# Two transformer layers with attention, modulation and top-two mixture-of-experts feed-forward

A Trainium2 kernel in Tile, and a series of changes to it. Each change is traced through the code, then its result is given.

The kernel takes 32 sequences as 16 chunks of 512 tokens through two layers, which makes 32 chunk passes of 16 steps each. One Python loop over `t` issues the work of every engine by hand: score, value and projection matmuls on PE, copies and exponentials on Activation, elementwise work on DVE and Pool, and loads and stores on SP. Except for the last chunk, tokens are routed to experts in groups of chunks: their rows are scattered to DRAM, a group's expert batches run at steps planned from `starts` to `done`, and the results are gathered back and added to `xs`. The last chunk runs through all experts densely, in the steps from `D0`. Within a step the `early` list runs before the `behind_` list and that before the `late` list; Tile adds the waits for data and for tile slots, so every slot must be given up by work that stands ahead in the engines' orders.

## The inputs

The reference program's inputs, by name, type and shape:

~~~text
L0_attn_x: float32 [32, 256, 128]
L0_attn_Wq: float32 [128, 128]
L0_attn_bq: float32 [128]
L0_attn_Wk: float32 [128, 128]
L0_attn_bk: float32 [128]
L0_attn_Wv: float32 [128, 128]
L0_attn_bv: float32 [128]
L0_attn_Wo: float32 [128, 128]
L0_attn_bo: float32 [128]
L0_attn_slopes: float32 [16]
L0_ffn_router_weight: float32 [128, 16]
L0_ffn_gate_up_proj: float32 [16, 128, 128]
L0_ffn_gate_up_proj_bias: float32 [16, 128]
L0_ffn_down_proj: float32 [16, 64, 128]
L0_ffn_down_proj_bias: float32 [16, 128]
L0_c: float32 [32, 128]
L0_wmod: float32 [128, 768]
L1_attn_W_query: float32 [16, 128, 8]
L1_attn_W_key: float32 [16, 128, 8]
L1_attn_W_val: float32 [16, 128, 8]
L1_attn_W_out: float32 [16, 8, 128]
L1_ffn_router_w: float32 [16, 128]
L1_ffn_Wg: float32 [16, 128, 64]
L1_ffn_Wu: float32 [16, 128, 64]
L1_ffn_Wd: float32 [16, 64, 128]
L1_ffn_Sg: float32 [128, 256]
L1_ffn_Su: float32 [128, 256]
L1_ffn_Sd: float32 [256, 128]
L1_ffn_shared_gate_w: float32 [128, 1]
L1_c: float32 [32, 128]
L1_wmod: float32 [128, 768]
~~~

## The kernel

This version passes the check below. Parts that the changes do not touch are left out, as marked.

~~~python
import math
from contextlib import ExitStack
import concourse.bass as bass
import concourse.tile as tile
from concourse import mybir
from concourse.masks import make_identity
from concourse._compat import with_exitstack
F32 = mybir.dt.float32
U32 = mybir.dt.uint32
I32 = mybir.dt.int32
AF = mybir.ActivationFunctionType
ALU = mybir.AluOpType
AX = mybir.AxisListType
PSUM = bass.MemoryType.PSUM
B, S, D = 32, 256, 128
H, HD = 16, 8
E, FI, FS = 16, 64, 256
EPS = 1e-5
P = 128
CB = 2
CT = CB * S
NT = CT // P
NCHUNK = B // CB
NQ = S // P
G, J, R = 2, 8, 16
ST, A, W = 4, 2, 32
R_ROW, R_COL = HD, HD + 1
NPAIR = E // 2
ALPHA, LIMIT = 1.702, 7.0
CHUNKS = 2 * NCHUNK
GROUPS = ((0, 8), (8, 16), (16, 23), (23, 28), (28, 31))
LAST = CHUNKS - 1
class Group:
    def __init__(self, k):
        self.k = k
        self.first, self.end = GROUPS[k]
        self.l = self.first // NCHUNK
        self.tokens = (self.end - self.first) * CT
        self.stride = self.tokens + P
        self.rows = E * self.stride + P
        self.tiles = 2 * self.tokens // P + E
        self.batches = self.tiles // NT
HR = D + 1
H_W = D
TILES = 2 * 8 * CT // P + E
V_BQ, V_BK, V_SQ, V_SK, V_KONE, V_QONE, V_BO, V_BG, V_BU, V_SG = 0, 2, 4, 6, 8, 9, 10, 11, 19, 27
NVEC = 28
# ... lines 48 to 80 left out
):
# ... lines 82 to 84 left out
    const = ctx.enter_context(tc.tile_pool(name="const", bufs=1))
    work = ctx.enter_context(tc.tile_pool(name="work", bufs=2))
    once = ctx.enter_context(tc.tile_pool(name="once", bufs=1))
    small = ctx.enter_context(tc.tile_pool(name="small", bufs=2))
    expp = ctx.enter_context(tc.tile_pool(name="expp", bufs=4))
    psc = ctx.enter_context(tc.tile_pool(name="psc", bufs=1, space=PSUM))
    ppv = ctx.enter_context(tc.tile_pool(name="ppv", bufs=1, space=PSUM))
    mm = ctx.enter_context(tc.tile_pool(name="pmm", bufs=1, space=PSUM))
    pe_ = ctx.enter_context(tc.tile_pool(name="pex", bufs=1, space=PSUM))
    dram = ctx.enter_context(tc.tile_pool(name="dram", bufs=1, space=bass.MemoryType.DRAM))
    groups = [Group(k) for k in range(len(GROUPS))]
    hs = [dram.tile([g.rows, HR], F32, tag=f"hs{g.k}", name=f"hs{g.k}") for g in groups]
    ys = [dram.tile([P * g.tiles, D], F32, tag=f"ys{g.k}", name=f"ys{g.k}") for g in groups]
    rows = [dram.tile([B, 7 * D], F32, tag=f"rows{l}", name=f"rows{l}") for l in range(2)]
    bgt = dram.tile([E, 2, FI], F32, tag="bgt", name="bgt")
    ctx.enter_context(
        tc.manual_schedule(engines={et.PE, et.Activation, et.DVE, et.Pool, et.SP})
    )
    early, behind_, late = {}, {}, {}
    def plan(at, where_, f, *args):
        where_.setdefault(at, []).append((f, args))
    def place_for(name, shape):
        return const.tile(shape, F32, tag=name, name=name)
    def loaded(name, src, shape, eng=None):
        t = place_for(name, shape)
        (eng or nc.sync).dma_start(t, src)
        return t
    def loaded_at(step, name, src, shape):
        t = place_for(name, shape)
        plan(step, early, nc.sync.dma_start, t, src)
        return t
    def x_rows(c):
        return x[c * CB : (c + 1) * CB].rearrange("b (t p) f -> p (b t) f", p=P)
    wms_ = once.tile([P, E, 2 * FI], F32, tag="wgu", name="wms").rearrange("p e n -> p (e n)")
# ... lines 119 to 131 left out
    bvc = loaded_at(-9, "bvc", bv.rearrange("(p n) -> p n", n=1), [P, 1])
    plan(-8, early, nc.sync.dma_start, wms[0][:, 2 * D :], wmod0[:, 2 * D :])
    wr = [loaded_at(-5, "wr0", wr0, [P, E])]
    plan(-4, early, nc.sync.dma_start, cts[1], cT1)
    plan(-3, early, nc.sync.dma_start, wms[1], wmod1)
    wq.append(loaded_at(40, "wq1", wq1, [P, G * P]))
    wk.append(loaded_at(41, "wk1", wk1, [P, G * P]))
    wv.append(loaded_at(42, "wv1", wv1, [P, D]))
    wo.append(loaded_at(43, "wo1", wo1, [P, D]))
    wr1g = place_for("wr1g", [P, E + 1])
    plan(44, early, nc.sync.dma_start, wr1g[:, :E], wr1)
    wr.append(wr1g)
    sg = loaded_at(45, "sg1", sg1, [P, FS])
    su = loaded_at(46, "su1", su1, [P, FS])
    sd = loaded_at(47, "sd1", sd1, [P, 2, D])
    ident = const.tile([P, P], F32, tag="ident", name="ident")
    make_identity(nc, ident)
    mhalf = const.tile([P, NT], F32, tag="mhalf", name="mhalf")
    nc.gpsimd.memset(mhalf, -0.5)
    pos = once.tile([P, NT, FI], F32, tag="s", name="pos").rearrange("p q n -> p (q n)")
    nc.gpsimd.iota(pos, [[1, S]], base=0, channel_multiplier=0, allow_small_or_imprecise_dtypes=True)
    iota_e = const.tile([P, NT, E], F32, tag="iota_e", name="iota_e")
    vaug = [
        const.tile([P, NT, G * ST, A, W], F32, tag=f"vaug{i}", name=f"vaug{i}") for i in range(2)
    ]
    mpad = [const.tile([P, G, NQ, J, R], F32, tag=f"mpad{i}", name=f"mpad{i}") for i in range(2)]
    bqs = const.tile([P, G], F32, tag="bqs", name="bqs")
    masks = const.tile([P, A], F32, tag="masks", name="masks")
    kones = const.tile([P, A], F32, tag="kones", name="kones")
    chosen = const.tile([P, NCHUNK, NT, 2], F32, tag="chosen", name="chosen")
    rowed = const.tile([P, NCHUNK, 2, NT], F32, tag="rowed", name="rowed")
    kadd = const.tile([P, G, S], F32, tag="kadd", name="kadd")
    ones = const.tile([P, P], F32, tag="ones", name="ones")
    part = const.tile([P, 1], F32, tag="part", name="part")
    below = const.tile([P, P], F32, tag="below", name="below")
    ebase = {
        s_: const.tile([P, NT, E], F32, tag=f"ebase{s_}", name=f"ebase{s_}")
        for s_ in sorted({g.stride for g in groups})
    }
    empty = const.tile([P, HR], F32, tag="empty", name="empty")
    tile0 = const.tile([E, TILES], F32, tag="tile0", name="tile0")
    upto = const.tile([E, E], F32, tag="upto", name="upto")
    aT = const.tile([FI + 1, NT, P], F32, tag="aT", name="aT")
# ... lines 175 to 188 left out
    def constants_2():
        for i in range(2):
            nc.gpsimd.memset(vaug[i], 0.0)
            for a in range(A):
                nc.gpsimd.memset(vaug[i][:, :, :, a, a * R + HD : a * R + HD + 1], 1.0)
# ... lines 194 to 209 left out
    def apart(ins, group, kept):
        tc.declare_no_dep(ins.ins, group=group, reason="rows of their own")
        tc.add_to_no_dep_group(group, ins.ins)
        kept.append(ins.ins)
    def behind(ins, kept):
        for k in kept:
            tc.add_manual_dep(
# ... lines 217 to 221 left out
    def per_seq(t, i):
        return t[:, i * S : (i + 1) * S]
    def of_seq(t):
        return t.rearrange("p (i n) d -> p i n d", i=CB)
    def wide_row(r):
        return r.unsqueeze(2).to_broadcast([P, CB, NT // CB, D])
    def where(C):
        return divmod(C, NCHUNK)
    def group_of(C):
        return next((g for g in groups if g.first <= C < g.end), None)
# ... lines 232 to 234 left out
    def unit(t):
        b, w = divmod(t, 4)
        C, w2 = divmod(b, CB * G)
        return C, w2 // G, w2 % G, w // 2, w % 2
    NU = CHUNKS * CB * G * 4
    AHEAD = 10
    other_homes = []
    def bank(n, name):
        return pe_.tile([P, CT], F32, tag=f"e{n}", name=name)
    def single(name):
        if other_homes:
            return bank(other_homes.pop(0), name)
        return mm.tile([P, CT], F32, tag="mm", name=name)
    mods, acts = {}, {}
    def condition(l):
        sig = small.tile([P, B], F32, tag="sig", name=f"sig{l}")
        nc.scalar.activation(sig, cts[l], AF.Tanh, scale=0.5)
        nc.vector.tensor_scalar(sig, sig, 0.5, 0.5, ALU.mult, ALU.add)
        acts[l] = small.tile([P, B], F32, tag="silu", name=f"silu{l}")
        nc.vector.tensor_tensor(acts[l], cts[l], sig, ALU.mult)
# ... lines 255 to 263 left out
    def keep_columns(l, p):
        mods[l] = const.tile([P, 2, B], F32, tag=f"mod{l}", name=f"mod{l}")
        nc.vector.tensor_copy(mods[l].rearrange("p k b -> p (k b)"), p[:, : 2 * B])
        nc.vector.tensor_scalar(mods[l][:, 1, :], mods[l][:, 1, :], 1.0, None, ALU.add)
    def mod_rows(l):
        def pe(p):
            nc.tensor.matmul(p[:B, : 4 * D], acts[l], wms[l][:, 2 * D : 6 * D], start=True, stop=True)
        def others(p):
            r = once.tile([P, NT, P], F32, tag="xT", name=f"r{l}")[:B]
            nc.vector.tensor_copy(r.rearrange("p k d -> p (k d)"), p[:B, : 4 * D])
            nc.vector.tensor_scalar(r[:, 2, :], r[:, 2, :], 1.0, None, ALU.add)
            t = work.tile([P, NT, D], F32, tag="yw", bufs=3, name=f"sgn{l}")[:B]
# ... lines 276 to 288 left out
    def bias_row():
        w = once.tile([P, NT, FI], F32, tag="a", name="wide")
        def before():
            nc.vector.tensor_copy(w[:, 0, :B], bvc.to_broadcast([P, B]))
            nc.vector.tensor_copy(w[:, 1, :B], vec[:, V_BO : V_BO + 1].to_broadcast([P, B]))
        def pe(p):
            nc.tensor.matmul(p[:B, :D], w[:, 0, :B], wo[0], start=True, stop=False)
            nc.tensor.matmul(p[:B, :D], w[:, 1, :B], ident, start=False, stop=True)
        def others(p):
            b_ = once.tile([P, NT, FI], F32, tag="g1", name="bop")[:B].rearrange("p q n -> p (q n)")
            nc.vector.tensor_copy(b_[:, :D], p[:B, :D])
            bo_row.append(b_[:, :D])
        return before, ("bop", pe, others)
    def expert_biases():
        def pe(p):
            nc.tensor.transpose(p[: 2 * NPAIR, :P], vec[:, V_BG : V_BG + 2 * NPAIR], ident)
        def others(p):
            b_ = once.tile([P, NT, FI], F32, tag="s", name="bts")[: 2 * NPAIR]
# ... lines 307 to 315 left out
    def stats(C, ab, n):
        l, c = where(C)
        u = f"_{ab}{C}"
        if n == 0:
            st = small.tile([P, NT, 6], F32, tag=f"st{ab}", name=f"st{u}")
            mv = small.tile([P, NT, 2], F32, tag=f"mv{ab}", name=f"mv{u}")
# ... lines 322 to 326 left out
        if n == 1:
            ve = small.tile([P, NT], F32, tag=f"ve{ab}", name=f"ve{u}")
            nc.vector.tensor_scalar(ve, mv[:, :, 1], EPS, None, ALU.add)
            sts[C, ab] = ve, mv
    def power(C, ab):
        ve, mv = sts[C, ab]
        rstd = small.tile([P, NT], F32, tag=f"rstd{ab}", name=f"rstd_{ab}{C}")
        nc.gpsimd.tensor_tensor(rstd, ve, mhalf, ALU.pow)
        sts[C, ab] = rstd, mv
    def offset(C, ab):
        rstd, mv = sts[C, ab]
        off = small.tile([P, NT], F32, tag=f"off{ab}", name=f"off_{ab}{C}")
        nc.vector.scalar_tensor_tensor(off, mv[:, :, 0], -1.0, rstd, ALU.mult, ALU.mult)
        sts[C, ab] = off, rstd
    def norm(C, ab, n):
        l, c = where(C)
        u = f"_{ab}{C}"
        if n == 0:
            xns[C, ab] = once.tile([P, NT, D], F32, tag=f"xn{ab}", name=f"xn{u}")
# ... lines 346 to 354 left out
    def turned(xn, u):
        p = single(f"xnT{u}")
        for t in range(NT):
            nc.tensor.transpose(p[:, t * P : (t + 1) * P], xn(t), ident)
        return p
    def turn_a(C):
        ps["ta", C] = turned(lambda t: xns[C, "a"][:, t, :], f"_a{C}")
    def mod_a(C):
        l, c = where(C)
        hTs[C] = once.tile([P, CT], F32, tag="hT", name=f"hT_a{C}")
# ... lines 365 to 373 left out
    def fetch_rows(C):
        l, c = where(C)
        bcs[C] = work.tile([P, CB, 3, D], F32, tag="bc", name=f"bc_{C}")
# ... lines 377 to 380 left out
        if l == 0:
            gbs[C] = once.tile([P, CB, D], F32, tag="gb", name=f"gb_{C}")
# ... lines 383 to 385 left out
    def add_bias(C):
        l, c = where(C)
        if l == 0:
            nc.vector.tensor_tensor(
                of_seq(xs[c]), of_seq(xs[c]), wide_row(gbs[C]), ALU.add
            )
    def gate_wo(C):
        l, c = where(C)
        wogs[C] = once.tile([P, CB, D], F32, tag="wog", name=f"wog_{C}")
        nc.gpsimd.tensor_tensor(
            wogs[C], wo[l].unsqueeze(1).to_broadcast([P, CB, D]), bcs[C][:, :, 0, :], ALU.mult
        )
    def h_rows(C):
        xn = xns[C, "b"]
        nc.gpsimd.tensor_tensor(of_seq(xn), of_seq(xn), wide_row(bcs[C][:, :, 2, :]), ALU.mult)
        hrows[C] = work.tile([P, NT, 2, HR], F32, tag="hrow", name=f"hrow_{C}")
# ... lines 402 to 407 left out
    def h_twice(C):
        if C == LAST:
            return
        nc.scalar.copy(hrows[C][:, :, 1, :D], hrows[C][:, :, 0, :D])
    def turn_b(C):
        ps["tb", C] = turned(lambda t: hrows[C][:, t, 0, :D], f"_b{C}")
    def keep_h(C):
        hTs[C, "b"] = (
            once.tile([P, CT], F32, tag="kr", name=f"hT_b{C}")
            if C == LAST - 1
            else work.tile([P, CT], F32, tag="hTb", name=f"hT_b{C}")
        )
        nc.scalar.copy(hTs[C, "b"], ps["tb", C])
    def logits(C):
        l, c = where(C)
        lp = mm.tile([P, NT, E + l], F32, tag="mm", name=f"lp_{C}")
# ... lines 424 to 428 left out
    def route(C):
        if C != LAST:
            next(routes[C])
    everyone = []
    def router(lp, C):
        l, c = where(C)
        u = f"_{C}"
        val = small.tile([P, NT, E], F32, tag="val", name=f"val{u}")
        m8 = small.tile([P, NT, 8], F32, tag="m8", name=f"m8{u}")
        i8 = small.tile([P, NT, 8], U32, tag="i8", name=f"i8{u}")
        ix = chosen[:, c]
        def two(t):
            nc.vector.max(m8[:, t, :], val[:, t, :])
            nc.vector.max_index(i8[:, t, :], m8[:, t, :], val[:, t, :])
        if l == 0:
# ... lines 444 to 451 left out
            d = small.tile([P, NT, 2], F32, tag="d", name=f"d{u}")
# ... lines 453 to 455 left out
            top = small.tile([P, NT, 2], F32, tag="top", name=f"top{u}")
            nc.scalar.activation(top, d, AF.Exp)
        else:
            lg = small.tile([P, NT, E + 1], F32, tag="lg", name=f"lg{u}")
            nc.vector.tensor_copy(lg, lp)
            yield
            mx = small.tile([P, NT, 1], F32, tag="mx", name=f"mx{u}")
            nc.vector.tensor_reduce(mx[:, :, 0], lg[:, :, :E], AX.X, ALU.max)
            df = small.tile([P, NT, E], F32, tag="df", name=f"df{u}")
            nc.vector.tensor_tensor(df, lg[:, :, :E], mx.to_broadcast([P, NT, E]), ALU.subtract)
            ex = small.tile([P, NT, E], F32, tag="exr", name=f"exr{u}")
            nc.scalar.activation(ex, df, AF.Exp)
            zt = small.tile([P, NT, 1], F32, tag="zt", name=f"zt{u}")
            nc.scalar.activation(zt, lg[:, :, E : E + 1], AF.Tanh, scale=0.5)
            yield
            zts[C] = small.tile([P, NT, 1], F32, tag="z", bufs=4, name=f"z{u}")
            nc.vector.tensor_scalar(zts[C], zt, 1.0, 0.25, ALU.add, ALU.mult)
            sm = small.tile([P, NT, 1], F32, tag="sm", name=f"sm{u}")
# ... lines 474 to 484 left out
        rs = small.tile([P, NT, 1], F32, tag="rs", name=f"rs{u}")
# ... lines 486 to 490 left out
        oh = small.tile([P, 2, NT, E], F32, tag="oh", name=f"oh{u}")
# ... lines 492 to 496 left out
        both = small.tile([P, NT, E], F32, tag="both", name=f"both{u}")
        if C == LAST:
            every = small.tile([P, NT, E], F32, tag="at", name=f"every{u}")
# ... lines 500 to 511 left out
        cnt = small.tile([P, NT + 1, E], F32, tag="cnt", bufs=3, name=f"cnt{u}")
# ... lines 513 to 521 left out
    def rank(C):
        if C == LAST:
            return
        rk = mm.tile([P, NT, E], F32, tag="mm", name=f"rk_{C}")
# ... lines 526 to 529 left out
    def slot_1(C):
        if C == LAST:
            return
        at = small.tile([P, NT, E], F32, tag="at", name=f"at_{C}")
        nc.vector.tensor_tensor(at, ps["rk", C], ebase[group_of(C).stride], ALU.add)
        oh, _ = places[C]
        nc.gpsimd.tensor_tensor(oh, oh, at.unsqueeze(1).to_broadcast([P, 2, NT, E]), ALU.mult)
    def slot_2(C):
# ... lines 538 to 543 left out
        slots[C] = small.tile([P, 2, NT], U32, tag="slot", name=f"slot_{C}")
# ... lines 545 to 559 left out
    def gate_rows(C, tag="yg"):
        l, c = where(C)
        gr = once.tile([P, CB, D], F32, tag=tag, name=f"yg{C}")
        nc.sync.dma_start(
            gr, rows[l][c * CB : (c + 1) * CB, 5 * D : 6 * D].partition_broadcast(P)
        )
        return gr
    shifts, gslots = {}, {}
    def y_slots(X):
        if X >= NCHUNK:
            find_slots(X - NCHUNK)
    def find_slots(C):
        l, c = where(C)
        oh = small.tile([P, 2, NT, E], F32, tag="oh2", bufs=1, name=f"oh2_{C}")
# ... lines 574 to 586 left out
        sh = small.tile([P, 2, NT], F32, tag="sh", name=f"sh_{C}")
        nc.vector.tensor_reduce(sh, oh, AX.X, ALU.add)
        gslots[C] = small.tile([P, 2, NT], U32, tag="gslot", name=f"gslot_{C}")
        nc.vector.tensor_tensor(gslots[C], sh, rowed[:, c], ALU.add)
    def gather(C, n):
        g = group_of(C)
        k, t = divmod(n, NT)
        if n == 0:
            yts[C] = work.tile([P, NT, D], F32, tag="y", name=f"yt{C}")
# ... lines 596 to 604 left out
    def y_gate(C):
        yts[C] = yts[C], gate_rows(C)
    def y_added(C):
        l, c = where(C)
        y, gr = yts[C]
        nc.vector.tensor_tensor(of_seq(y), of_seq(y), wide_row(gr), ALU.mult)
        nc.vector.tensor_tensor(xs[c], y, xs[c], ALU.add)
# ... lines 612 to 621 left out
    def y_add(X):
        if X >= NCHUNK:
            y_added(X - NCHUNK)
    def proj_q(C, g):
        l, c = where(C)
        ps["q", C, g] = single(f"qp_{C}_{g}")
        nc.tensor.matmul(
            ps["q", C, g], wq[l][:, g * P : (g + 1) * P], hTs[C], start=True, stop=True
        )
    def keep_q(C, g):
        l, c = where(C)
        if g == 0:
            qas[C] = work.tile([P, G, CT], F32, tag="qa", name=f"qa_{C}")
# ... lines 635 to 639 left out
    def proj_k(C, g):
        l, c = where(C)
        ps["k", C, g] = single(f"kp_{C}_{g}")
        nc.tensor.matmul(
            ps["k", C, g], wk[l][:, g * P : (g + 1) * P], hTs[C], start=True, stop=True
        )
# ... lines 646 to 654 left out
    def keep_k(C, g):
        l, c = where(C)
        if g == 0:
            kas[C] = work.tile([P, A, G, CT], F32, tag="ka", name=f"ka_{C}")
# ... lines 659 to 662 left out
        krs[C, g] = once.tile([P, CT], F32, tag="kr", name=f"kr_{C}_{g}")
# ... lines 664 to 669 left out
    def keep_k2(C, g):
        if where(C)[0] == 0:
            mask_k(C, g, krs[C, g])
    def proj_v(C):
        l, c = where(C)
        vp = mm.tile([P, NT, D], F32, tag="mm", name=f"vp_{C}")
# ... lines 676 to 680 left out
    def keep_v(C):
        for a in range(A):
            nc.scalar.copy(
                vaug[C % 2][:, :, :, a, a * R : a * R + HD],
                ps["v", C].rearrange("p t (g a d) -> p t g a d", a=A, d=HD)[:, :, :, a, :],
            )
    def copy_pv(C, i):
        cus[C, i] = once.tile([P, G, S], F32, tag="cu", name=f"cu_{C}_{i}")
        nc.scalar.copy(cus[C, i], pvs[C, i])
    def turn_pv(C, i):
        tp = mm.tile([P, NQ * G * J, R], F32, tag="mm", name=f"tp_{C}_{i}")
# ... lines 692 to 700 left out
    def divide(C, i):
        tp = ps["tp", C, i]
        rec = small.tile([P, NQ * G * J, 1], F32, tag="rec", name=f"rec_{C}_{i}")
        nc.vector.reciprocal(rec, tp[:, :, HD : HD + 1])
        cx = once.tile([P, NQ * G * J, HD], F32, tag="cx", name=f"cx_{C}_{i}")
# ... lines 706 to 715 left out
    def keep_ctx(C, i):
        if i == 0:
            ctxs[C] = once.tile([P, CT], F32, tag="ctxT", name=f"ctxT_{C}")
        nc.scalar.copy(per_seq(ctxs[C], i), ps["c", C, i][:, :S])
    def proj_o(C):
        ps["y", C] = mm.tile([P, NT, D], F32, tag="mm", name=f"y_{C}")
# ... lines 722 to 729 left out
    def add_o(C):
        l, c = where(C)
        nc.vector.tensor_tensor(xs[c], ps["y", C], xs[c], ALU.add)
# ... lines 733 to 742 left out
    def shift_q(C, i):
        q2 = work.tile([P, G, S], F32, tag="q2", name=f"q2_{C}_{i}")
# ... lines 745 to 804 left out
    def do(t, what, dc, *rest):
        C = t // 16 + dc
        if 0 <= C < CHUNKS:
            what(C, *rest)
    def pair(kind, name):
        return psc.tile([P, 2, NQ * S], F32, tag=f"sc{kind}", name=name)
    def maxima_parts(t, kind=1):
        C, i, s, a, half = unit(t)
        sc = pair(kind, f"s1_{t}")
        todo = []
        for n in range(NQ):
            for jj in range(2):
                r = slice((2 * half + jj) * W, (2 * half + jj + 1) * W)
# ... lines 818 to 825 left out
        def after():
            to = mpad[i][:, s, :, 4 * half + a : 4 * half + a + 3 : 2, R_ROW]
            nc.vector.tensor_reduce(
                to.rearrange("p n j -> p j n"),
                sc.rearrange("p j (n s) -> p j n s", n=NQ),
                AX.X,
                ALU.max,
# ... lines 833 to 835 left out
    def weigh_parts(t):
        C, i, s, a, half = unit(t)
        half = 1 - half
        sc = pair(0, f"s2_{t}")
        todo = []
        for n in range(NQ):
            for jj in range(2):
                r = slice((2 * half + jj) * W, (2 * half + jj + 1) * W)
# ... lines 844 to 851 left out
        def after():
            ex = expp.tile([P, 2, NQ * S], F32, tag="ex", name=f"ex_{t}")
            nc.scalar.activation(ex, sc, AF.Exp)
            exs[t] = ex
        return todo, after
    def values(t, n):
        C, i, s, a, _ = unit(t)
        if s == 0 and a == 0 and n == 0:
            pvs[C, i] = ppv.tile([P, G, S], F32, tag="pv", name=f"pv_{C}_{i}")
        for j in range(ST):
            ex = exs[t if j < 2 else t - 1]
            nc.tensor.matmul(
                pvs[C, i][j * W : (j + 1) * W, s, :],
                vaug[C % 2][:, i * NQ + n, s * ST + j, a, :],
                ex[:, j % 2, n * S : (n + 1) * S],
                start=(a == 0 and n == 0),
                stop=(a == 1 and n == NQ - 1),
            )
    def held(t, engine, top):
        return nc.values_load_multi_w_load_instructions(
            t,
            engines=[engine],
            min_val=0,
            max_val=top,
            skip_runtime_bounds_check_because="made on the chip from counts of tokens, within these bounds for any counts",
        )[1]
    weights = {}
    def fetch_weights(l):
        wgu = once.tile([P, E, 2 * FI], F32, tag="wgu", name=f"wgu{l}")
        wdd = once.tile([FI + 1, E, D], F32, tag="wdd", name=f"wdd{l}")
        for n, w in enumerate(((wg0, wu0), (wg1, wu1))[l]):
            nc.sync.dma_start(
                wgu[:, :, n * FI : (n + 1) * FI], w.rearrange("p (e i) -> p e i", e=E)
# ... lines 885 to 896 left out
    def table_jobs(g):
        k = g.k
        tn = g.tiles
        begins = once.tile([1, E], I32, tag="begins", name=f"begins{k}")
        nn = once.tile([E, 1], F32, tag="nn", name=f"nn{k}")
        nt = once.tile([E, 1], F32, tag="nt", name=f"nt{k}")
        end = once.tile([E, 1], F32, tag="end", name=f"end{k}")
        rest = once.tile([E, 1], F32, tag="rest", name=f"rest{k}")
        used = once.tile([E, TILES], F32, tag="used", name=f"used{k}")
        shift = once.tile([E, 1], F32, tag="shift1", name=f"shift_{k}")
        wide_shift = once.tile([E, P], F32, tag="wshift", name=f"wshift{k}")
        row = once.tile([1, TILES], F32, tag="row", name=f"row{k}")
        table = small.tile([1, 2, TILES], I32, tag="table", name=f"table{k}")
        def count(p):
            last = cnts[g.end - 1][:, NT, :]
            nc.tensor.matmul(p[:E, 0:1], last, ones[:, 0:1], start=True, stop=True)
            nc.tensor.matmul(p[:1, P : P + E], ones[:, 0:1], last, start=True, stop=True)
# ... lines 914 to 924 left out
        def add_up(p):
            nc.tensor.matmul(p[:E, 0:1], upto, nt, start=True, stop=True)
        def added_up(p):
            nc.vector.tensor_copy(end, p[:E, 0:1])
            nc.vector.tensor_scalar(rest, nt, -1.0, float(g.stride), ALU.mult, ALU.add)
            nc.vector.tensor_scalar(used[:, :tn], tile0[:, :tn], end, None, ALU.is_ge)
            nc.vector.tensor_tensor(shift, end, nt, ALU.subtract)
            nc.vector.tensor_scalar(wide_shift, ones[:E, :], shift, None, ALU.mult)
        def look_up(p):
            nc.tensor.matmul(p[:1, 0:tn], ones[:E, 0:1], used[:, :tn], start=True, stop=True)
            nc.tensor.matmul(p[:1, tn : 2 * tn], rest, used[:, :tn], start=True, stop=True)
            nc.tensor.matmul(
                p[:, 2 * tn : 2 * tn + E], wide_shift, ident[:E, :E], start=True, stop=True
            )
        def looked_up(p):
# ... lines 940 to 947 left out
            shifts[k] = small.tile([P, E], F32, tag="shift", bufs=3, name=f"shift{k}")
            nc.vector.tensor_tensor(
                shifts[k], p[:, 2 * tn : 2 * tn + E], ebase[g.stride][:, 0, :], ALU.subtract
            )
        return [
# ... lines 953 to 955 left out
        ]
    hl, es, bgs, xTs, gus, acs, yps, yws, pst, mids = {}, {}, {}, {}, {}, {}, {}, {}, {}, {}
    def load(g, b):
        k = g.k
        if g is groups[-1] and b % 9 < 4:
            t = expp.tile([P, 2, NQ * S], F32, tag="ex", name=f"hl{k}_{b}")
            hl[k, b] = t.rearrange("p j n -> p (j n)")[:, : NT * HR].rearrange("p (q n) -> p q n", q=NT)
        else:
            hl[k, b] = work.tile([P, NT, HR], F32, tag="hl", bufs=5, name=f"hl{k}_{b}")
        for q, v in enumerate(held(tables[k][:, 1, b * NT : (b + 1) * NT], et.SP, g.rows - P)):
            ins = nc.sync.dma_start(hl[k, b][:, q, :], hs[k][bass.ds(v, P), :])
            if b == 0 and q == 0:
                behind(ins, scattered[k])
    def load_bias(g, b):
        k = g.k
        if g.l == 0:
            bgs[k, b] = once.tile([1, NT, 2 * FI], F32, tag="bg", name=f"bg{k}_{b}")
            flat = bgt.rearrange("e n i -> (e n i)").rearrange("(o f) -> o f", o=1)
            for q, v in enumerate(held(tables[k][:, 0, b * NT : (b + 1) * NT], et.SP, (E - 1) * P)):
                nc.sync.dma_start(bgs[k, b][:, q, :], flat[:, bass.ds(v, P)])
    def turn(g, b):
        k = g.k
        es[k, b] = held(tables[k][:, 0, b * NT : (b + 1) * NT], et.PE, (E - 1) * P)
        p = bank("a", f"t{k}_{b}").rearrange("p (q n) -> p q n", q=NT)
        for q in range(NT):
            nc.tensor.transpose(p[:, q, :], hl[k, b][:, q, :D], ident)
        pst[k, b] = p
    def keep_turned(g, b):
        k = g.k
        xTs[k, b] = once.tile([P, NT, P], F32, tag="xT", name=f"xT{k}_{b}")
        nc.scalar.copy(xTs[k, b], pst[k, b])
    def up(g, b):
        k = g.k
        p = bank("b" if g is groups[-1] else "a", f"gu{k}_{b}")
        gus[k, b] = p.rearrange("p (q n) -> p q n", q=NT)
        if g.l == 0:
            nc.tensor.matmul(
                p, ones[:1, :], bgs[k, b].rearrange("o q n -> o (q n)"), start=True, stop=False
            )
        for q in range(NT):
            nc.tensor.matmul(
                gus[k, b][:, q, :],
                xTs[k, b][:, q, :],
                weights[g.l][0][:, bass.ds(es[k, b][q], P)],
                start=(g.l == 1),
                stop=(g.l == 1 or q == NT - 1),
            )
    def act_1(g, b):
        k = g.k
        gate, upv = gus[k, b][:, :, :FI], gus[k, b][:, :, FI:]
        s = once.tile([P, NT, FI], F32, tag="s", name=f"s{k}_{b}")
        a_ = once.tile([P, NT, FI], F32, tag="a", name=f"a{k}_{b}")
        acs[k, b] = a_
        if g.l == 0:
            g1 = once.tile([P, NT, FI], F32, tag="g1", name=f"g1{k}_{b}")
            nc.vector.tensor_scalar(g1, gate, LIMIT, None, ALU.min)
            nc.vector.tensor_scalar(a_, upv, LIMIT, -LIMIT, ALU.min, ALU.max)
            mids[k, b] = s, g1
        else:
            nc.scalar.activation(s, gate, AF.Tanh, scale=0.5)
            nc.vector.scalar_tensor_tensor(a_, s, 1.0, gate, ALU.add, ALU.mult)
            nc.vector.tensor_tensor(a_, upv, a_, ALU.mult)
    def act_1b(g, b):
        if g.l == 0:
            s, g1 = mids[g.k, b]
            nc.scalar.activation(s, g1, AF.Tanh, scale=ALPHA / 2)
    def act_2(g, b):
        if g.l == 0:
            k = g.k
            s, g1 = mids[k, b]
            nc.vector.scalar_tensor_tensor(g1, s, 1.0, g1, ALU.add, ALU.mult)
            nc.vector.scalar_tensor_tensor(acs[k, b], acs[k, b], 1.0, g1, ALU.add, ALU.mult)
    def other_bank(g, n, name):
        return pair(n, name)[:, 0, :] if g is groups[-1] else bank("b", name)
    def turn_act(g, b):
        k = g.k
        p = other_bank(g, 0, f"aT{k}_{b}").rearrange("p (q n) -> p q n", q=NT)
        for q in range(NT):
            nc.tensor.transpose(p[:FI, q, :], acs[k, b][:, q, :], ident)
        pst["a", k, b] = p
    def keep_act(g, b):
        nc.scalar.copy(aT[:FI], pst["a", g.k, b][:FI])
    def down(g, b):
        k = g.k
        kk = FI + 1 - g.l
        yps[k, b] = other_bank(g, 1, f"y{k}_{b}").rearrange("p (q n) -> p q n", q=NT)
        for q in range(NT):
            nc.tensor.matmul(
                yps[k, b][:, q, :],
                aT[:kk, q, :],
                weights[g.l][1][:kk, bass.ds(es[k, b][q], P)],
                start=True,
                stop=True,
            )
    def weigh(g, b):
        k = g.k
        yws[k, b] = work.tile([P, NT, D], F32, tag="yw", bufs=3, name=f"yw{k}_{b}")
        nc.vector.tensor_tensor(
            yws[k, b], yps[k, b], hl[k, b][:, :, H_W : H_W + 1].to_broadcast([P, NT, D]), ALU.mult
        )
    def put(g, b):
        k = g.k
        ins = nc.sync.dma_start(
            ys[k][b * CT : (b + 1) * CT, :].rearrange("(q p) d -> p q d", p=P), yws[k, b]
        )
        returned[k].append(ins.ins)
    sums, dn_ps, dn_as, dn_aT, dn_pt = [], {}, {}, {}, {}
    UNITS = [(t, part) for t in range(NT) for part in (0, 1, 2)]
    def pairs_weights():
        t = work.tile([P, G, CT], F32, tag="qa", name="wpairs")
        t = t.rearrange("p g (q d) -> p (g q) d", d=D)
        nc.sync.dma_start(t, wd1.rearrange("p (q d) -> p q d", d=D))
        sums.append(t)
    def dense_gates():
        sums.append(gate_rows(LAST, "gb"))
        sums.append(ppv.tile([P, G, S], F32, tag="pv", name="ysum").rearrange("p g (t d) -> p (g t) d", d=D))
    def dense_up(n):
        t, part = UNITS[n]
        dn_ps[n] = p = pair(n % 2, f"du{n}")
        hT = hTs[LAST, "b"][:, t * P : (t + 1) * P]
        if part < 2:
            for q in range(2):
                at = (2 * part + q) * CT
                nc.tensor.matmul(
                    p[:, q, :], hT, weights[1][0][:, at : at + CT], start=True, stop=True
                )
        else:
            for q, w in enumerate((sg, su)):
                nc.tensor.matmul(p[:, 0, q * FS : (q + 1) * FS], hT, w, start=True, stop=True)
    def dense_act(n):
        t, part = UNITS[n]
        p = dn_ps[n]
        s = once.tile([P, G, S], F32, tag="cu", name=f"ds{n}").rearrange("p g s -> p (g s)")
        a_ = work.tile([P, G, S], F32, tag="q2", name=f"da{n}").rearrange("p g s -> p (g s)")
        dn_as[n] = a_
        if part < 2:
            gu = p.rearrange("p k (e n i) -> p (k e) n i", n=2, i=FI)
            gate, upv = gu[:, :, 0, :], gu[:, :, 1, :]
            s, a_ = (v.rearrange("p (e i) -> p e i", i=FI) for v in (s, a_))
            w = everyone[0][:, t, 8 * part : 8 * part + 8].unsqueeze(2).to_broadcast([P, 8, FI])
        else:
            gate, upv = p[:, 0, :FS], p[:, 0, FS:]
            s, a_ = s[:, :FS], a_[:, :FS]
            w = zts[LAST][:, t, :].to_broadcast([P, FS])
        nc.scalar.activation(s, gate, AF.Tanh, scale=0.5)
        nc.vector.scalar_tensor_tensor(a_, s, 1.0, gate, ALU.add, ALU.mult)
        nc.vector.tensor_tensor(a_, upv, a_, ALU.mult)
        nc.vector.tensor_tensor(a_, a_, w, ALU.mult)
    def dense_turn(n):
        m = 4 if UNITS[n][1] < 2 else 2
        dn_pt[n] = single(f"dt{n}")
        for q in range(m):
# ... lines 1108 to 1110 left out
    def dense_keep(n):
        m = 4 if UNITS[n][1] < 2 else 2
        dn_aT[n] = once.tile([P, CT], F32, tag=("ctxT", "hT")[n % 2], name=f"dT{n}")
        nc.scalar.copy(dn_aT[n][:, : m * P], dn_pt[n][:, : m * P])
    def dense_down(n):
        t, part = UNITS[n]
        w = sums[0][:, 4 * part : 4 * part + 4, :] if part < 2 else sd
        m = 4 if part < 2 else 2
        for q in range(m):
            nc.tensor.matmul(
                sums[2][:, t, :],
                dn_aT[n][:, q * P : (q + 1) * P],
                w[:, q, :],
                start=(part == 0 and q == 0),
                stop=(part == 2 and q == m - 1),
            )
    def dense_add(t):
        l, c = where(LAST)
        y = work.tile([P, NT, D], F32, tag="yw", bufs=3, name=f"dy{t}")[:, 0, :]
        nc.vector.tensor_tensor(y, sums[2][:, t, :], sums[1][:, t * CB // NT, :], ALU.mult)
# ... lines 1131 to 1134 left out
    def shared_jobs(C):
        l, c = where(C)
        hT = hTs[C, "b"]
        def gate_job(n):
            def pe(p):
                nc.tensor.matmul(p, sg[:, n * P : (n + 1) * P], hT, start=True, stop=True)
            def others(p):
                sas[C, n] = a_ = work.tile([P, CT], F32, tag="sa", name=f"sa{C}_{n}")
                nc.scalar.activation(a_, p, AF.Tanh, scale=0.5)
                nc.vector.scalar_tensor_tensor(a_, a_, 1.0, p, ALU.add, ALU.mult)
            return (f"sg{C}_{n}", pe, others)
        def up_job(n):
            def pe(p):
                nc.tensor.matmul(p, su[:, n * P : (n + 1) * P], hT, start=True, stop=True)
            def others(p):
                nc.vector.tensor_tensor(sas[C, n], p, sas[C, n], ALU.mult)
                if n == 1:
                    sgr[C] = once.tile([P, CB, D], F32, tag="gb", name=f"sgr{C}")
# ... lines 1153 to 1168 left out
        def down_others(p):
            so = p.rearrange("p (t d) -> p t d", t=NT)
            o = work.tile([P, NT, D], F32, tag="sa", name=f"so_{C}")
            for t in range(NT):
# ... lines 1173 to 1179 left out
                )
            return lambda: nc.vector.tensor_tensor(xs[c], o, xs[c], ALU.add)
        return [gate_job(0), up_job(0), gate_job(1), up_job(1), (f"so{C}", down_pe, down_others)]
    done, starts = {}, {}
    free_from = 0
    for g in groups:
        base = max(16 * (g.end + 1) + (11 if g is not groups[-1] else 12), free_from)
        if g is not groups[-1]:
            base += (1 - base) % 3
        starts[g.k] = base
        pace, back, end_ = (1, 2, 4) if g is groups[-1] else (3, 4, 6)
        for b in range(g.batches):
            s0 = base + pace * b
            plan(s0 - ((3 if pace == 1 else 5) if b else 2), early, load, g, b)
            plan(s0 - 1, early, load_bias, g, b)
            plan(s0 + back + 1, early, keep_act, g, b)
            plan(s0 + 2, early, act_1, g, b)
            plan(s0 + 1, early, keep_turned, g, b)
            plan(s0 + 2, behind_, act_1b, g, b)
            plan(s0 + back, early, act_2, g, b)
            plan(s0 + end_, early, weigh, g, b)
            plan(s0 + end_, behind_, put, g, b)
        for b in range(g.batches + 3):
            for f, behind_turn in ((turn, 0), (up, 1), (down, back + 1), (turn_act, back)):
                at = base + pace * b
                n = b
                if pace == 1:
                    n, at = b - behind_turn, base + b
                else:
                    at += behind_turn
                if 0 <= n < g.batches:
                    plan(at, late, f, g, n)
        s0 = base + pace * (g.batches - 1)
        free_from = s0 + 3
        done[g.k] = s0 + end_
        if g.l == 0:
            assert done[g.k] < 16 * (g.first + NCHUNK - 3) + 13, (g.k, done[g.k])
    last_of_0 = max(done[g.k] for g in groups if g.l == 0)
    plan(20, early, fetch_weights, 0)
    plan(last_of_0 + 1, early, fetch_weights, 1)
    def store(C):
        nc.sync.dma_start(
            out[(C - NCHUNK) * CB : (C - NCHUNK + 1) * CB].rearrange("b (t p) f -> p (b t) f", p=P),
            xs[C - NCHUNK],
        )
    ROOM = (2, 2, 2, 2, 1, 1, 1, 1, 1, 1, 0, 2, 2, 2, 2, 2)
    END_ROOM = (2, 2, 2, 1, 0, 0, 0, 0, 0, 1, 0, 2)
    END = 0
    at, left = 16 * (CHUNKS - 3) + 4, 0
    for g in groups:
        if g.l == 0:
            continue
        if at < done[g.k] + 2:
            at, left = done[g.k] + 2, 0
        for C in range(g.first, g.end):
            plan(at, behind_, find_slots, C)
            for n in range(8):
                while left == 0:
                    at += 1
                    left = ROOM[at % 16] if at < NU else (END_ROOM[at - NU] if at < NU + 12 else 3)
                left -= 1
                plan(at, behind_, gather, C, n)
            plan(at, behind_, y_gate, C)
            plan(at + 1, behind_, y_added, C)
            plan(at + 2, early, store, C)
            END = max(END, at + 3)
    plan(16 * LAST + 2, early, pairs_weights)
    R0, D0 = 16 * (LAST + 1) + 13, done[groups[-1].k]
    plan(D0 - 1, behind_, dense_gates)
    for n in range(len(UNITS) + 2):
        if n >= 2:
            plan(D0 + n, late, dense_down, n - 2)
            if UNITS[n - 2][1] == 2:
                plan(D0 + n + 1, early, dense_add, UNITS[n - 2][0])
        if n < len(UNITS):
            plan(D0 + n, late, dense_up, n)
            plan(D0 + n + 1, early, dense_act, n)
        if 1 <= n <= len(UNITS):
            plan(D0 + n, late, dense_turn, n - 1)
            plan(D0 + n + 1, early, dense_keep, n - 1)
    END = max(END, D0 + len(UNITS) + 4)
    for at, where_ in enumerate((early, behind_, early, behind_, early, early)):
        plan(R0 + at // 2, where_, lambda: next(routes[LAST]))
    jobs = []
    after_job = []
    condition(0)
    first_bank = bank("a", "mod0")
    mod_columns(0, first_bank)
    for n in range(2):
# ... lines 1269 to 1288 left out
    before_bias, bias_job = bias_row()
    plan(-1, behind_, before_bias)
    plan(1, behind_, constants_3)
    plan(2, behind_, condition, 1)
    jobs.extend(
        [
            bias_job,
            mod_rows(0),
            expert_biases(),
            ("mod1", lambda p: mod_columns(1, p), lambda p: keep_columns(1, p)),
            mod_rows(1),
        ]
# ... lines 1301 to 1305 left out
    for t in range(-AHEAD, END):
        place = t % 16
        m2, after2 = weigh_parts(t) if 0 <= t < NU else ([], None)
        if t < 0:
            if t % 2 == 0:
                (m1, after1), (m2, held_back) = (
                    maxima_parts(t + n + AHEAD, 1 - n) for n in range(2)
                )
            else:
                m1, after1 = [], held_back
        else:
            m1, after1 = maxima_parts(t + AHEAD) if t + AHEAD < NU else ([], None)
        for n in range(NQ):
            for out_, lhs, rhs in m1[2 * n : 2 * n + 2] + m2[2 * n : 2 * n + 2]:
                nc.tensor.matmul(out_, lhs, rhs, start=True, stop=True)
# ... lines 1321 to 1323 left out
        after_job.clear()
        for f, args in early.get(t, ()):
            f(*args)
        for stage in on_others[place]:
            if t < 0 and (stage[0], t // 16 + stage[1]) in ((keep_q, 0), (keep_v, 0)):
                continue
            do(t, *stage)
# ... lines 1331 to 1337 left out
        for stage in on_others_late.get(place, ()):
            if t < 0 and stage[0] is offset and t // 16 + stage[1] == 1:
                continue
            do(t, *stage)
        for f, args in behind_.get(t, ()):
            f(*args)
        if 2 <= t <= NU + 1:
            values(t // 2 * 2 - 1, t % 2)
        if place in on_pe and not (t < 0 and on_pe[place][0] is proj_v):
            do(t, *on_pe[place])
        for g in groups:
            if t == 16 * (g.end + 1) + 1:
                jobs[:0] = table_jobs(g)
        if place == 12 and NCHUNK <= t // 16 - 1 < LAST:
            jobs.extend(shared_jobs(t // 16 - 1))
        for f, args in late.get(t, ()):
            f(*args)
        if t >= 0 and jobs and (t >= NU or t % 3 == 0):
            for n in range(2 if t >= NU else 1):
                if n == 1 and not (jobs and name[:2] == "sg" and jobs[0][0][:2] == "su"):
                    break
                name, pe, others = jobs.pop(0)
                p = pair((t + n) % 2, name)[:, 0, :] if t >= NU else bank("a", name)
                pe(p)
                after_job.append((others, p))
    assert not jobs and not after_job
def _laid_out(d):
    import numpy as np
    f = {k: np.asarray(v) for k, v in d.items()}
    c = np.ascontiguousarray
    def heads(w):
        o = np.zeros((w.shape[0], G, J, R), np.float32)
        o[..., :HD] = w.reshape(w.shape[0], G, J, HD)
        return o.reshape(w.shape[0], G * P)
    def rows(v):
        return heads(v[None]).reshape(G, P).T
    def at(r, v):
        o = np.zeros((J, R, G), np.float32)
        o[:, r, :] = np.broadcast_to(v, (H,)).reshape(G, J).T
        return o.reshape(P, G)
    def down(w):
        return c(w.reshape(NPAIR, 2 * FI, D).transpose(1, 0, 2)).reshape(P, NPAIR * D)
    def wide(w):
        return c(w.transpose(1, 0, 2)).reshape(D, -1)
    vec = np.zeros((P, NVEC), np.float32)
    vec[:, V_BQ : V_BQ + G] = rows(f["L0_attn_bq"])
    vec[:, V_BK : V_BK + G] = rows(f["L0_attn_bk"])
    vec[:, V_SQ : V_SQ + G] = at(R_ROW, f["L0_attn_slopes"])
    vec[:, V_SK : V_SK + G] = at(R_COL, f["L0_attn_slopes"])
    vec[:, V_KONE] = at(R_ROW, np.float32(1))[:, 0]
    vec[:, V_QONE] = at(R_COL, np.float32(1))[:, 0]
    vec[:, V_BO] = f["L0_attn_bo"]
    gub = f["L0_ffn_gate_up_proj_bias"]
# ... lines 1391 to 1394 left out
    for p in range(NPAIR):
        for e in range(2):
            sel[p, e, :, 2 * p + e] = 1.0
    gu = f["L0_ffn_gate_up_proj"]
    return {
        "x": c(f["L0_attn_x"]),
# ... lines 1401 to 1428 left out
def kernel(**inputs):
# ... lines 1430 to 1435 left out
    for name, a in _laid_out(inputs).items():
        arrays[f"in_{name}_dram"] = a
        args[name] = nc.dram_tensor(
            f"in_{name}_dram", a.shape, _mybir.dt.from_np(a.dtype), kind="ExternalInput"
        ).ap()
    args["out"] = nc.dram_tensor("out_0_dram", (B, S, D), F32, kind="ExternalOutput").ap()
# ... lines 1442 to 1446 left out
~~~

## The check

Each version is built for the chip and then run in the instruction-level simulator with its race detector on. The run must end, and the outputs must be finite and agree with the reference within bounds. A version can fail by a data race (a PSUM bank conflict among them), a semaphore race, a deadlock, NaN or inf, wrong values, a read of memory that it has not written, or a refusal by the build. The simulator fills memory that was never written with NaN and refuses most reads of bytes that still belong to an earlier tile. Tile gives a tile its slot at its first write; tiles of one tag take their slots in the order in which the code first writes them, while other ready work may be reordered; a deadlock over slots is found when the kernel is built.

## Change 1, to the kernel above

~~~diff
--- before.py
+++ after.py
@@ -957,11 +957,7 @@
     hl, es, bgs, xTs, gus, acs, yps, yws, pst, mids = {}, {}, {}, {}, {}, {}, {}, {}, {}, {}
     def load(g, b):
         k = g.k
-        if g is groups[-1] and b % 9 < 4:
-            t = expp.tile([P, 2, NQ * S], F32, tag="ex", name=f"hl{k}_{b}")
-            hl[k, b] = t.rearrange("p j n -> p (j n)")[:, : NT * HR].rearrange("p (q n) -> p q n", q=NT)
-        else:
-            hl[k, b] = work.tile([P, NT, HR], F32, tag="hl", bufs=5, name=f"hl{k}_{b}")
+        hl[k, b] = work.tile([P, NT, HR], F32, tag="hl", bufs=5, name=f"hl{k}_{b}")
         for q, v in enumerate(held(tables[k][:, 1, b * NT : (b + 1) * NT], et.SP, g.rows - P)):
             ins = nc.sync.dma_start(hl[k, b][:, q, :], hs[k][bass.ds(v, P), :])
             if b == 0 and q == 0:
~~~

`load` now takes every batch's `hl` tile from the five-slot `hl` tag of `work`, where five of the last group's ten batches used `expp`'s `ex` slots. Two things are to be checked: whether each `load` waiting on SP for an `hl` slot can get it from an earlier batch's `weigh`, and whether the `gate_rows` queued behind that `load` reach `y_added` without blocking that `weigh`.

After its first batch the last group plans `load` `early` at `s0 - 3`. For group 4, with base 524 and a pace of one step, batch b loads at step 521 + b, while `weigh` of batch b - 5, the last reader of the slot it takes, is planned at 523 + b. Batch 7 therefore reaches SP at step 528, with batches 2 to 6 in the five slots, and needs `weigh` of batch 2 on DVE at step 530. SP stands there: the Trainium skill, page "DMA: Bandwidth & Descriptors", puts a DMA's wait on the issuing sequencer.

Group 3 is done at 520, so its gathers open at 523 with room 2, 3, 3. Chunk 23 takes steps 523 to 525 and chunk 24 takes 526 to 528. `y_gate(24)` follows in `behind_` of 528, on SP after the load of batch 7. `y_added(24)` stands on DVE at 529 and reads that `gr`.

The circle closes: the load waits for `weigh` of batch 2, `weigh` stands behind `y_added(24)`, that waits for `gate_rows(24)`, and this stands behind the load. PE then stops too, because `act_1` of batch 4 cannot empty `bank("b")` for the next `up`.

Verdict: it deadlocks.

Result: the version deadlocked.

~~~text
DeadlockException: Deadlock detected!
Tile hl4_7_22750 (needed by I-22760, InstDMACopy from kernel.py::962) is waiting for a slot of tag 'hl' of pool 'work' (bufs=5); all of that tag's slots are held by hl4_2_22458, hl4_3_22484, hl4_4_22530, hl4_5_22602, hl4_6_22675.
Tile gu4_5_22928 (needed by I-22929, InstMatmult from kernel.py::992) is waiting for a slot of tag 'eb' of pool 'pex' (bufs=1); all of that tag's slots are held by gu4_4_22864.
If the tiles on a line above must be live at the same time, raise bufs= for their tag or give some of them another tag.
  line 1438, in kernel: with _tile.TileContext(nc) as tc:
~~~

## Change 2, to the kernel above

~~~diff
--- before.py
+++ after.py
@@ -28,7 +28,7 @@
 NPAIR = E // 2
 ALPHA, LIMIT = 1.702, 7.0
 CHUNKS = 2 * NCHUNK
-GROUPS = ((0, 8), (8, 16), (16, 23), (23, 28), (28, 31))
+GROUPS = ((0, 8), (8, 16), (16, 23), (23, 27), (27, 31))
 LAST = CHUNKS - 1
 class Group:
     def __init__(self, k):
@@ -957,11 +957,7 @@
     hl, es, bgs, xTs, gus, acs, yps, yws, pst, mids = {}, {}, {}, {}, {}, {}, {}, {}, {}, {}
     def load(g, b):
         k = g.k
-        if g is groups[-1] and b % 9 < 4:
-            t = expp.tile([P, 2, NQ * S], F32, tag="ex", name=f"hl{k}_{b}")
-            hl[k, b] = t.rearrange("p j n -> p (j n)")[:, : NT * HR].rearrange("p (q n) -> p q n", q=NT)
-        else:
-            hl[k, b] = work.tile([P, NT, HR], F32, tag="hl", bufs=5, name=f"hl{k}_{b}")
+        hl[k, b] = work.tile([P, NT, HR], F32, tag="hl", bufs=5, name=f"hl{k}_{b}")
         for q, v in enumerate(held(tables[k][:, 1, b * NT : (b + 1) * NT], et.SP, g.rows - P)):
             ins = nc.sync.dma_start(hl[k, b][:, q, :], hs[k][bass.ds(v, P), :])
             if b == 0 and q == 0:
@@ -986,7 +982,7 @@
         nc.scalar.copy(xTs[k, b], pst[k, b])
     def up(g, b):
         k = g.k
-        p = bank("b" if g is groups[-1] else "a", f"gu{k}_{b}")
+        p = bank("a", f"gu{k}_{b}")
         gus[k, b] = p.rearrange("p (q n) -> p q n", q=NT)
         if g.l == 0:
             nc.tensor.matmul(
@@ -1187,29 +1183,27 @@
         if g is not groups[-1]:
             base += (1 - base) % 3
         starts[g.k] = base
-        pace, back, end_ = (1, 2, 4) if g is groups[-1] else (3, 4, 6)
         for b in range(g.batches):
-            s0 = base + pace * b
-            plan(s0 - ((3 if pace == 1 else 5) if b else 2), early, load, g, b)
+            if g is not groups[-1]:
+                s0 = base + 3 * b
+                plan(s0 - (5 if b else 2), early, load, g, b)
+                back, end_ = 4, 6
+            else:
+                s0 = base + 2 * b
+                plan(s0 - (3 if b else 2), early, load, g, b)
+                back, end_ = 3, 5
             plan(s0 - 1, early, load_bias, g, b)
-            plan(s0 + back + 1, early, keep_act, g, b)
+            plan(s0, late, turn, g, b)
+            plan(s0 + 1, early, keep_turned, g, b)
+            plan(s0 + 1, late, up, g, b)
             plan(s0 + 2, early, act_1, g, b)
-            plan(s0 + 1, early, keep_turned, g, b)
             plan(s0 + 2, behind_, act_1b, g, b)
             plan(s0 + back, early, act_2, g, b)
+            plan(s0 + back, late, turn_act, g, b)
+            plan(s0 + back + 1, early, keep_act, g, b)
+            plan(s0 + back + 1, late, down, g, b)
             plan(s0 + end_, early, weigh, g, b)
             plan(s0 + end_, behind_, put, g, b)
-        for b in range(g.batches + 3):
-            for f, behind_turn in ((turn, 0), (up, 1), (down, back + 1), (turn_act, back)):
-                at = base + pace * b
-                n = b
-                if pace == 1:
-                    n, at = b - behind_turn, base + b
-                else:
-                    at += behind_turn
-                if 0 <= n < g.batches:
-                    plan(at, late, f, g, n)
-        s0 = base + pace * (g.batches - 1)
         free_from = s0 + 3
         done[g.k] = s0 + end_
         if g.l == 0:
@@ -1258,8 +1252,9 @@
             plan(D0 + n, late, dense_turn, n - 1)
             plan(D0 + n + 1, early, dense_keep, n - 1)
     END = max(END, D0 + len(UNITS) + 4)
-    for at, where_ in enumerate((early, behind_, early, behind_, early, early)):
-        plan(R0 + at // 2, where_, lambda: next(routes[LAST]))
+    for at, n in ((D0, 1), (D0 + 1, 4)):
+        early.setdefault(at, [])[:0] = [(lambda: [next(routes[LAST]) for _ in range(n_)], ()) for n_ in (n,)]
+    plan(D0, behind_, lambda: next(routes[LAST]))
     jobs = []
     after_job = []
     condition(0)
~~~

The last two groups become (23, 27) and (27, 31); the last runs every two steps with all `hl` tiles in `work` and `up` in `bank("a")`, and `routes[LAST]` advances at `D0`. Two things are to be checked: whether `turn` and `up` hand over `bank("a")` in an order every engine can follow, and whether `lp`'s `mm` slot can stay occupied until `D0`.

Group 4 starts at base 524 with 12 batches at `s0 = base + 2 * b`. `turn` writes `bank("a")` in `late` of s0 and `keep_turned` reads it in `early` of s0 + 1. `up` writes it in `late` of s0 + 1, `act_1` reads it in `early` of s0 + 2, and the next `turn` comes in `late` of s0 + 2. Each writer thus finds its predecessor's reader already issued. Jobs use `pair` from `NU` = 512 on. The `hl` slots hold as well: batch b loads at 521 + 2b, two steps after `weigh` of batch b - 5 at 519 + 2b.

`D0` is 546 + 5 = 551, and the first advance there runs `nc.vector.tensor_copy(lg, lp)`. `do` admits no chunk above 31, `route` and `rank` do nothing for `LAST`, and chunk 31's projections and turns precede its logits by data. The next tile of tag `mm` is `dense_turn`'s, in `late` of 552, after that copy. Two advances run at 551, and the other four stand at the front of `early` at 552, ahead of `dense_act(0)`.

Verdict: it passes the check.

Result: the version passed the check.

## Change 3, to the kernel above

~~~diff
--- before.py
+++ after.py
@@ -945,7 +945,7 @@
                 table[:, 1, :tn], row[:, :tn], float(E * g.stride), None, ALU.min
             )
             tables[k] = table
-            shifts[k] = small.tile([P, E], F32, tag="shift", bufs=3, name=f"shift{k}")
+            shifts[k] = small.tile([P, E], F32, tag="shift", name=f"shift{k}")
             nc.vector.tensor_tensor(
                 shifts[k], p[:, 2 * tn : 2 * tn + E], ebase[g.stride][:, 0, :], ALU.subtract
             )
~~~

The `shift` tag in `small` drops from three buffers to the pool's two. Two things are to be checked: whether the last `find_slots` of group 1 is issued on DVE before `looked_up` writes `shift3`, and whether the last `find_slots` of group 2 is issued before `looked_up` writes `shift4`.

Each group writes one `shift` tile in `looked_up`, and `find_slots` of that group's chunks reads it. With two slots, `shift3` must take the slot of `shift1`, because `shift2` is still read for chunks 16 to 22. Group 3's table jobs enter `jobs` at `t == 16 * (g.end + 1) + 1` = 465, so `looked_up` for it cannot be issued before that step. The layer-0 `assert` gives the step before which a group must be done, which points to the start of its first chunk's gathers: `16 * (g.first + NCHUNK - 3) + 13`. Sixteen steps per chunk bring chunk 15 to 461, and its `find_slots` comes before its gathers, so it stands ahead of `shift3` in order.

`shift4` takes the slot of `shift2`. Group 4's table jobs enter at 16 * 32 + 1 = 513. Group 2's 56 gathers start at 469, and the 48th falls on step 500, so `find_slots(22)` is planned there, 13 steps earlier. `shift2` over `shift0` is wider still: group 2's jobs enter at 385, and chunk 7's gathers start at 333. Every new tile finds its slot's last reader already issued.

Verdict: it passes the check.

Result: the version passed the check.

## Change 4, on top of change 2

~~~diff
--- before.py
+++ after.py
@@ -28,7 +28,7 @@
 NPAIR = E // 2
 ALPHA, LIMIT = 1.702, 7.0
 CHUNKS = 2 * NCHUNK
-GROUPS = ((0, 8), (8, 16), (16, 23), (23, 27), (27, 31))
+GROUPS = ((0, 8), (8, 16), (16, 23), (23, 28), (28, 31))
 LAST = CHUNKS - 1
 class Group:
     def __init__(self, k):
@@ -957,7 +957,11 @@
     hl, es, bgs, xTs, gus, acs, yps, yws, pst, mids = {}, {}, {}, {}, {}, {}, {}, {}, {}, {}
     def load(g, b):
         k = g.k
-        hl[k, b] = work.tile([P, NT, HR], F32, tag="hl", bufs=5, name=f"hl{k}_{b}")
+        if g is groups[-1] and b % 9 < 4:
+            t = expp.tile([P, 2, NQ * S], F32, tag="ex", name=f"hl{k}_{b}")
+            hl[k, b] = t.rearrange("p j n -> p (j n)")[:, : NT * HR].rearrange("p (q n) -> p q n", q=NT)
+        else:
+            hl[k, b] = work.tile([P, NT, HR], F32, tag="hl", bufs=5, name=f"hl{k}_{b}")
         for q, v in enumerate(held(tables[k][:, 1, b * NT : (b + 1) * NT], et.SP, g.rows - P)):
             ins = nc.sync.dma_start(hl[k, b][:, q, :], hs[k][bass.ds(v, P), :])
             if b == 0 and q == 0:
@@ -982,7 +986,7 @@
         nc.scalar.copy(xTs[k, b], pst[k, b])
     def up(g, b):
         k = g.k
-        p = bank("a", f"gu{k}_{b}")
+        p = bank("b" if g is groups[-1] else "a", f"gu{k}_{b}")
         gus[k, b] = p.rearrange("p (q n) -> p q n", q=NT)
         if g.l == 0:
             nc.tensor.matmul(
@@ -1252,9 +1256,8 @@
             plan(D0 + n, late, dense_turn, n - 1)
             plan(D0 + n + 1, early, dense_keep, n - 1)
     END = max(END, D0 + len(UNITS) + 4)
-    for at, n in ((D0, 1), (D0 + 1, 4)):
-        early.setdefault(at, [])[:0] = [(lambda: [next(routes[LAST]) for _ in range(n_)], ()) for n_ in (n,)]
-    plan(D0, behind_, lambda: next(routes[LAST]))
+    for at, where_ in enumerate((early, behind_, early, behind_, early, early)):
+        plan(R0 + at // 2, where_, lambda: next(routes[LAST]))
     jobs = []
     after_job = []
     condition(0)
~~~

The groups return to (23, 28) and (28, 31), five `hl` tiles return to `ex`, `up` returns to `bank("b")` and `routes[LAST]` to `R0`, while the two-step pace stays. Two things are to be checked: whether each `ex` slot is free when `load` reuses it, and whether `act_1` has read `up`'s result before the next `up` takes `bank("b")`.

`expp` has four `ex` slots. The exponentials end with unit 511, whose `values` are issued at steps 512 and 513. Group 4 has base 524 and 10 batches two steps apart. Batches 0 to 3 load into `ex` at 522, 523, 525 and 527, after every reader of the exponentials was issued. Batch 9 loads at 539 and takes batch 0's slot, which `turn` read at 524 and `weigh` at 529. Batches 4 to 8 are five tiles for the five `hl` slots, left by group 3, whose last `weigh` is at 520. No load waits for later work on DVE.

`up` of batch b writes `bank("b")` in `late` of 525 + 2b. `act_1` issues all its reads of `gate` and `upv` in `early` of 526 + 2b, and the next `up` comes in `late` of 527 + 2b. `turn_act` and `down` of this group are in `pair(0)` and `pair(1)`, and group 3's last `down`, at 519, was read at 520. `turn` has `bank("a")` alone from 524 on. The routes advance at 525 to 527, far ahead of `D0` = 547.

Verdict: it passes the check.

Result: the version passed the check.

## Change 5, to the kernel above

~~~diff
--- before.py
+++ after.py
@@ -1244,7 +1244,7 @@
             plan(at + 2, early, store, C)
             END = max(END, at + 3)
     plan(16 * LAST + 2, early, pairs_weights)
-    R0, D0 = 16 * (LAST + 1) + 13, done[groups[-1].k]
+    D0 = done[groups[-1].k]
     plan(D0 - 1, behind_, dense_gates)
     for n in range(len(UNITS) + 2):
         if n >= 2:
@@ -1258,8 +1258,9 @@
             plan(D0 + n, late, dense_turn, n - 1)
             plan(D0 + n + 1, early, dense_keep, n - 1)
     END = max(END, D0 + len(UNITS) + 4)
-    for at, where_ in enumerate((early, behind_, early, behind_, early, early)):
-        plan(R0 + at // 2, where_, lambda: next(routes[LAST]))
+    for at, n in ((D0, 1), (D0 + 1, 4)):
+        early.setdefault(at, [])[:0] = [(lambda: [next(routes[LAST]) for _ in range(n_)], ()) for n_ in (n,)]
+    plan(D0, behind_, lambda: next(routes[LAST]))
     jobs = []
     after_job = []
     condition(0)
~~~

The six advances of `routes[LAST]` move from three steps at `R0` to `D0` and `D0 + 1`, and `R0` is removed. Two things are to be checked: whether nothing needs the `mm` slot held by `lp` before the advance at `D0` reads it, and whether `everyone` and `zts[LAST]` are filled before `dense_act` uses them.

`lp` of chunk 31 holds the one slot of tag `mm`, and `nc.vector.tensor_copy(lg, lp)` stands before the router's first layer-1 `yield`. `D0` is `done` of the last group, 533 + 4 = 537, so the copy is issued in `early` of 537. Before that step no one asks for the slot: `do` admits no chunk above 31, `route` and `rank` do nothing for `LAST`, and the projections and turns of chunk 31 precede its logits by data. The last group's batches use `bank` and `pair` tiles. The next `mm` tile is `dense_turn(0)`'s, in `late` of 538.

The old loop made six advances over three steps from `R0`. The new lines make one in `early` of 537, one in `behind_` of 537, and four that the slice `[:0]` puts at the front of `early` at 538, six again. `zts[C]` is made in the third advance. `dense_act(0)` is planned in `early` of 538 and runs after these four, so the generator stands at the same point as before and `everyone[0]` is present. Nothing in the six advances waits for a dense step.

Verdict: it passes the check.

Result: the version passed the check.

## Change 6, to the kernel above

~~~diff
--- before.py
+++ after.py
@@ -986,7 +986,7 @@
         nc.scalar.copy(xTs[k, b], pst[k, b])
     def up(g, b):
         k = g.k
-        p = bank("b" if g is groups[-1] else "a", f"gu{k}_{b}")
+        p = bank("a", f"gu{k}_{b}")
         gus[k, b] = p.rearrange("p (q n) -> p q n", q=NT)
         if g.l == 0:
             nc.tensor.matmul(
~~~

`up` writes its product into `bank("a")` for the last group too, where it used `bank("b")`. Two things are to be checked: whether `up` can get `bank("a")` after the next batch's `turn` while `keep_turned` writes the single `xT` slot, and whether the Activation order of `act_1` and `keep_turned` agrees with the PE order of `turn` and `up`.

For the last group, with base 524 and a pace of one step, the `late` list takes `turn` before `up` in each step. At 525 PE gets `turn` of batch 1 and then `up` of batch 0. `turn` takes `bank("a")` once `keep_turned` of batch 0 has read it. `up` now asks for the same bank, whose one slot is held by the tile that `turn` has just written. Only `keep_turned` of batch 1, in `early` of 526, can free it. That copy writes an `xT` tile, also one slot, held by batch 0 until this very `up` has read it.

The plans for batch 0 are made before those for batch 1, so Activation meets `act_1` of batch 0 first at 526, and its `nc.scalar.activation(s, gate, ...)` needs the product of `up`. The Trainium skill, page "PSUM — Partial Sum Buffer", gives ScalarE a strict FIFO and matmuls program order. So `up` waits for `keep_turned`, `keep_turned` stands behind `act_1`, and `act_1` waits for `up`. This circle is met before the one through `xT`, and either alone stops the kernel.

Verdict: it deadlocks.

Result: the version deadlocked.

~~~text
DeadlockException: Deadlock detected!
Tile gu4_0_22590 (needed by I-22591, InstMatmult from kernel.py::996) is waiting for a slot of tag 'ea' of pool 'pex' (bufs=1); all of that tag's slots are held by t4_1_22585.
If the tiles on a line above must be live at the same time, raise bufs= for their tag or give some of them another tag.
  line 1442, in kernel: with _tile.TileContext(nc) as tc:
~~~
